# A change to a kernel

A Trainium2 kernel in raw Bass. Each change is traced through the code before it is run; then its result is given, and at the end why.

## The inputs

The reference program's inputs, by name, type and shape:

~~~text
x: float32 [8, 256, 256]
ctx_2048: float32 [8, 64, 256]
itok_Sx4_0_63: int32 [256, 4]
L0_xattn_desc_router: float32 [64, 256]
L0_xattn_W_q: float32 [256, 256]
L0_xattn_b_q: float32 [256]
L0_ffn_router_w: float32 [16, 256]
L0_ffn_e_bias: float32 [16]
L0_ffn_gate_up_proj: float32 [16, 192, 256]
L0_ffn_down_proj: float32 [16, 256, 96]
L0_ffn_shared_gate_w: float32 [96, 256]
L0_ffn_shared_up_w: float32 [96, 256]
L0_ffn_shared_down_w: float32 [256, 96]
L1_xattn_context_lens: int32 [1]
L1_xattn_Wq: float32 [256, 256]
L1_xattn_bq: float32 [256]
L1_xattn_gq: float32 [256]
L1_xattn_Wk: float32 [256, 256]
L1_xattn_bk: float32 [256]
L1_xattn_gk: float32 [256]
L1_xattn_Wv: float32 [256, 256]
L1_xattn_bv: float32 [256]
L1_xattn_Wk_img: float32 [256, 256]
L1_xattn_bk_img: float32 [256]
L1_xattn_gk_img: float32 [256]
L1_xattn_Wv_img: float32 [256, 256]
L1_xattn_bv_img: float32 [256]
L1_xattn_Wo: float32 [256, 256]
L1_xattn_bo: float32 [256]
L1_ffn_w_gate: float32 [8, 256]
L1_ffn_w1: float32 [8, 704, 256]
L1_ffn_w2: float32 [8, 256, 704]
L1_ffn_w3: float32 [8, 704, 256]
~~~

## The kernel

This version passes the check below. Parts that the changes do not touch are left out, as marked.

~~~python
import math
from contextlib import ExitStack
import numpy as np
import concourse.bass as bass
from concourse import mybir
F32 = mybir.dt.float32
BF16 = mybir.dt.bfloat16
I32 = mybir.dt.int32
ALU = mybir.AluOpType
ACT = mybir.ActivationFunctionType
AX = mybir.AxisListType
P = 128
B, S, D = 8, 256, 256
KD = D // P
NT = B * S // P
TB = S // P
NK = 64
TOPK_SETS = 4
E0, I0 = 16, 96
C0 = E0 * I0 // P + 1
E1, I1 = 8, 704
C1 = -(-I1 // P)
H, HD = 16, 16
NEG = -3.0e38
FOUND = 3.0e38
ROUND = 12582912.0
Q_IN = 128
Q_OUT = 65536.0
HALF1 = I1 // 2
W13 = 2 * I1
# ... lines 31 to 37 stand in the diff
    return [float(v) for v in c.convert(kind=np.polynomial.Polynomial).coef]
def program(nc, x_in, ctx_in, ctxT_in, itok_in, descT_in, wq0_in, bq0_in, rw0_in, ebias_in,
            gu0_in, dn0_in, wq1_in, bq1_in, gq1_in, wk1_in, bk1_in, gk1_in, wv1_in, bv1_in,
            wo1_in, bo1_in, wg1_in, wexp_in, out_rows):
    with ExitStack() as st:
        def sb(name, shape, dt=F32):
            return st.enter_context(nc.sbuf_tensor(name, shape, dt))
# ... lines 45 to 51 stand in the diff
            v = tensor[:, first:first + int(np.prod(shape))]
            names = "abcd"[:len(shape)]
            if len(shape) > 1:
                v = v.rearrange(f"p ({' '.join(names)}) -> p {' '.join(names)}",
# ... lines 56 to 62 stand in the diff
        kvar = view(wexp, 4096, B * NK // P)
        krst = view(wexp, 4100, B * NK // P)
        kdiag = view(wexp, 4608, B * NK // P, P)
# ... lines 66 to 74 left out
        negmask = view(wexp, 13568, TB, NK)
        hit = view(wexp, 13696, TB, NK)
# ... lines 77 to 81 left out
        sg0 = view(wexp, late + KD * GU0 + C0 * D, 2, 512)
        hm0 = view(wexp, late + KD * GU0 + C0 * D + 1024, 2, 512)
        h0 = view(wexp, late + KD * GU0 + C0 * D + 2048, 2, 512)
# ... lines 85 to 90 stand in the diff
        spread = arena[0:96, 1792:2560].bitcast(BF16)
        sc0 = view(arena, 2560, NT, E0)
        sel0 = view(arena, 2816, NT, E0 + 4)
# ... lines 94 to 96 left out
        shift = view(arena, 0, H * NK)
        probs = view(arena, 1024, H * NK)
        sqT = view(arena, 2048, 2, KD, S)
# ... lines 100 to 106 stand in the diff
        zz = view(arena, 1408, NT, E1)
        po = view(arena, 1536, NT, E1)
        keep = view(arena, 1664, NT, E1)
        slot = view(arena, 1792, NT, E1)
        cum = view(arena, 1920, 2, NT, E1)
        xt1 = view(arena, 0, 2, KD, P)
# ... lines 113 to 120 stand in the diff
        st6 = sb("st6", [P, TB, 6])
        mv = sb("mv", [P, TB, 2])
        mean = sb("mean", [P, NT])
        carrier = sb("carrier", [P, 1])
        ve = sb("ve", [P, NT])
        rstd = sb("rstd", [P, NT])
        mhalf = sb("mhalf", [P, 1])
        m8 = sb("m8", [P, NT, 8])
        t8 = sb("t8", [P, NT, 8])
# ... lines 130 to 143 stand in the diff
        kT = sb("kT", [P, KD, B * NK])
        vbd = sb("vbd", [P, B, H // 2, 2 * (HD + 1)])
# ... lines 146 to 148 left out
        rec1 = sb("rec1", [P, H])
        ssq = sb("ssq", [P, NT])
# ... lines 151 to 164 stand in the diff
            return ps[:, 512 * i:512 * (i + n)]
        a_exp, a_masked, a_max, a_mixed = sem("a_exp"), sem("a_masked"), sem("a_max"), sem("a_mixed")
        a_picked, a_rec, a_route, a_routed = sem("a_picked"), sem("a_rec"), sem("a_route"), sem("a_routed")
        a_scored, a_top, a_turned, a_wT = sem("a_scored"), sem("a_top"), sem("a_turned"), sem("a_wT")
        a_wts = sem("a_wts")
        b_c3, b_cT, b_down, b_hidden = sem("b_c3"), sem("b_cT"), sem("b_down"), sem("b_hidden")
        b_logits, b_max, b_prod, b_sig = sem("b_logits"), sem("b_max"), sem("b_prod"), sem("b_sig")
# ... lines 172 to 192 stand in the diff
        ln_stats, ln_turned, ln_var = sem("ln_stats"), sem("ln_turned"), sem("ln_var")
        pool_fill, pool_slot, pool_step = sem("pool_fill"), sem("pool_slot"), sem("pool_step")
# ... lines 195 to 202 stand in the diff
        def each(eng, n, lead, step, body):
            for i in range(lead):
                body(i, i)
            with eng.Fori(0, (n - lead) // step) as turn:
                for j in range(step):
                    body(turn * step + (lead + j), lead + j)
        block = st.enter_context(nc.Block())
        @block.sync
        def _(sp):
            x_v = x_in.rearrange("b (j p) d -> p (b j) d", p=P)
            half = NT // 2
            rows_v = out_rows.rearrange("(t p) d -> p t d", p=P)
# ... lines 215 to 221 left out
            for k in range(KD):
                for m, src in enumerate((wk1_in, wv1_in)):
                    sp.dma_start(wkv[:, k, m, :], src[k * P:(k + 1) * P, :]).then_inc(in_kv, 16)
                for r in range(2):
                    sp.dma_start(ctxT[:, k, :, r, :], ctxT_in[k * P:(k + 1) * P, :].rearrange(
                        "p (b n) -> p b n", b=B)).then_inc(in_kv, 16)
            for m, src in enumerate((bq1_in, gq1_in, bk1_in, gk1_in)):
                sp.dma_start(vecs[:, m, :], src).then_inc(in_kv, 16)
            sp.dma_start(bv_row, bv1_in.unsqueeze(0)).then_inc(in_kv, 16)
            sp.dma_start(rw0[:, :, :], rw0_in.rearrange("(k p) n -> p k n", p=P)).then_inc(in_rest, 16)
            sp.dma_start(ebias[:, :], ebias_in.partition_broadcast(P)).then_inc(in_rest, 16)
# ... lines 233 to 267 stand in the diff
            pool.memset(ident[:, :], 0.0).then_inc(pool_step, 1)
# ... lines 269 to 275 stand in the diff
                               base=0, pattern=[[-1, P]], channel_multiplier=1).then_inc(pool_step, 1)
            pool.affine_select(out=hmask[:, :], in_=hmask[:, :], compare_op=ALU.is_ge, fill=0.0,
                               base=0, pattern=[[-HD, H // 2]], channel_multiplier=1).then_inc(pool_step, 1)
            pool.wait_ge(pool_step, 7)
            pool.affine_select(out=hmask[:, :], in_=hmask[:, :], compare_op=ALU.is_ge, fill=0.0,
# ... lines 281 to 290 stand in the diff
            pool.wait_ge(pool_slot, 1)
            pool.affine_select(out=upper[:, :], in_=upper[:, :], compare_op=ALU.is_ge, fill=0.0,
                               base=-1, pattern=[[1, P]], channel_multiplier=-1).then_inc(pool_slot, 1)
# ... lines 294 to 302 left out
            pool.tensor_tensor(krst, kvar, mhalf[:, 0:1].broadcast_to([P, B * NK // P]), ALU.pow).then_inc(k_pow, 1)
# ... lines 304 to 306 left out
            for part in range(3):
                pool.wait_ge(pool_step, 10 + part)
# ... lines 309 to 316 stand in the diff
                for m in range(KD):
                    pool.tensor_tensor(
                        kbd[:, k % 2, m * 512:(m + 1) * 512].rearrange("p (h n) -> p h n", h=H // 2),
                        kT[:, m:m + 1, bass.ds(b * NK, NK)].broadcast_to([P, H // 2, NK]),
                        hmask[:, :].unsqueeze(2).broadcast_to([P, H // 2, NK]),
# ... lines 322 to 351 stand in the diff
                def one(b, k):
                    act.wait_ge(ln_turned, norm * B + b + 1)
                    act.activation(xnT[:, :, bass.ds(b * S, S)],
# ... lines 355 to 383 left out
            def silu_group(g, k):
                for c in range(C0):
# ... lines 386 to 388 left out
                        act.wait_ge(b_prod, i if c == 0 else i - 1)
# ... lines 390 to 396 stand in the diff
                    act.wait_ge(c_ssq, b - 1)
                for m in range(KD):
                    act.activation(sqT[:, k % 2, m, :], bank(2 + k % 2)[:, m * S:(m + 1) * S], ACT.Square,
                                   bias=vecs[:, 0, m:m + 1]).then_inc(c_sq, 1)
                    act.activation(xnT[:, m, bass.ds(b * S, S)], bank(2 + k % 2)[:, m * S:(m + 1) * S],
                                   ACT.Identity, bias=vecs[:, 0, m:m + 1]).then_inc(c_qT, 1)
# ... lines 403 to 414 left out
            def copy_probs(t, k):
                act.wait_ge(c_turned, t + 1)
                if k >= 2:
                    act.wait_ge(c_pv, t - 1)
                act.activation(pT[:, k % 2, :, :], bank(2, 2).rearrange("p (c n) -> p c n", c=8),
                               ACT.Copy).then_inc(c_pT, 1)
            def copy_att(t, k):
                act.wait_ge(c_attT, t + 1)
# ... lines 423 to 432 stand in the diff
            pick_tile(0, 0)
# ... lines 434 to 444 stand in the diff
                               scale=rstd[:, bass.ds(t, 1)]).then_inc(xr_rows, 1)
            def copy_slot_rows(i, k):
                act.wait_ge(d_xturned, i + 1)
# ... lines 448 to 466 left out
        def _(pe):
# ... lines 468 to 531 left out
            for b in range(B):
                pe.wait_ge(a_wT, b // 2 + 1)
                if b >= 2:
                    pe.wait_ge(x_new, TB * (b - 1))
                for j in range(TB):
                    t = b * TB + j
                    mm = pe.matmul(bank(6 + b % 2)[:, j * D:(j + 1) * D], wT[:, t * P:(t + 1) * P], ctx_sb[:, b, :],
# ... lines 539 to 545 stand in the diff
                for k in range(KD):
# ... lines 547 to 549 left out
            pe.wait_ge(in_ffn0, 48)
# ... lines 551 to 570 left out
            def ffn0_group(g, k):
                if k:
                    up0(g, 0, k)
                    down0(g - 1, C0 - 1, k)
                for c in range(C0 - 1):
                    if k or c >= 2:
                        pe.wait_ge(b_hidden, g * C0 + c - 1)
                    pe.matmul(bank(4 + c % 2), spread[:, c * P:(c + 1) * P], cT[:, bass.ds(g * 512, 512)],
                              start=True, stop=True).then_inc(b_spread, 1)
                    up0(g, c + 1, k)
                    down0(g, c, k)
# ... lines 582 to 605 left out
            def squares(b, k):
                pe.wait_ge(c_sq, b * KD + KD)
                for j in range(TB):
                    for m in range(KD):
                        mm = pe.matmul(bank(7)[:, bass.ds(b * TB + j, 1)], sqT[:, k % 2, m, j * P:(j + 1) * P],
                                       ones[:, 0:1], start=(m == 0), stop=(m == KD - 1))
                mm.then_inc(c_ssq, 1)
            def queries_squares(b, k):
# ... lines 614 to 620 stand in the diff
                pe.wait_ge(c_qt, t + 1)
                if k % TB == 0:
                    pe.wait_ge(c_kbd, t + KD)
                if k:
                    pe.wait_ge(c_shift, t)
# ... lines 626 to 644 left out
            def turn_att(t, k):
                pe.wait_ge(c_att, t + 1)
                if k:
                    pe.wait_ge(c_attTc, t)
                for m in range(KD):
                    mm = pe.transpose(bank(5)[:, m * P:(m + 1) * P], att[:, m * P:(m + 1) * P], ident[:, :])
                mm.then_inc(c_attT, 1)
            def project(t, k):
                pe.wait_ge(c_attTc, t + 1)
# ... lines 654 to 682 stand in the diff
            for t in range(NT):
                if t % TB == 0:
                    pe.wait_ge(ln_copied, 3 * B + t // TB + 1)
                for h in range(KD):
# ... lines 687 to 697 stand in the diff
                    pe.wait_ge(d_xt, i)
                for h in range(KD):
                    mm = pe.transpose(bank(7)[:, h * P:(h + 1) * P], xg[:, k % 2, h * P:(h + 1) * P], ident[:, :])
                mm.then_inc(d_xturned, 1)
# ... lines 702 to 732 left out
            def block_pe(i, k, more=True):
# ... lines 734 to 736 left out
                if more:
                    turn_slots(i + 1, k + 1)
# ... lines 739 to 747 stand in the diff
        @block.vector
        def _(dve):
            def stats(norm, b):
                dve.memset(carrier[:, :], 0.0)
                for j in range(TB):
                    dve.bn_stats(st6[:, j, :], x_sb[:, b * TB + j, :]).then_inc(ln_stats, 1)
                dve.wait_ge(ln_stats, (norm * B + b) * TB + TB)
                dve.memset(carrier[:, :], 0.0)
                for j in range(TB):
                    dve.bn_aggr(mv[:, j, :], st6[:, j, :]).then_inc(ln_mv, 1)
                dve.wait_ge(ln_mv, (norm * B + b) * TB + TB)
                dve.tensor_copy(mean[:, bass.ds(b * TB, TB)], mv[:, :, 0])
                dve.tensor_scalar(ve[:, bass.ds(b * TB, TB)], mv[:, :, 1], 1e-5, None,
                                  ALU.add).then_inc(ln_var, 1)
# ... lines 762 to 780 left out
            dve.wait_ge(in_x1, 16)
# ... lines 782 to 784 left out
            dve.wait_ge(in_itok, 16)
            dve.wait_ge(pool_step, 9)
# ... lines 787 to 799 stand in the diff
            dve.wait_ge(s_mask, 2 + TB * TOPK_SETS)
            def pick(b, k):
                dve.wait_ge(a_scored, 4 * (b // 4 + 1))
                pair = bass.ds(b * TB, TB)
                dve.tensor_tensor(ms[:, pair, :], bank(2, 2).rearrange("p (t n) -> p t n", t=NT)[:, pair, :],
                                  negmask, ALU.add).then_inc(a_masked, 1)
# ... lines 806 to 847 left out
            def mix_sets(b, k):
                dve.wait_ge(a_mixed, b + 1)
                for j in range(TB):
                    t = b * TB + j
                    dve.scalar_tensor_tensor(out=x_sb[:, t, :], in0=bank(6 + k % 2)[:, j * D:(j + 1) * D],
                                             scalar=recs[:, bass.ds(t, 1)], in1=x_sb[:, t, :],
                                             op0=ALU.mult, op1=ALU.add).then_inc(x_new, 1)
                dve.wait_ge(x_new, b * TB + TB)
                stats(1, b)
# ... lines 857 to 863 stand in the diff
            dve.memset(arena[:, 1024:1792], 0.0).then_inc(b_step, 1)
            dve.wait_ge(b_sig, 1)
            dve.tensor_tensor(sel0[:, :, 0:E0], sc0, ebias[:, :].unsqueeze(1).broadcast_to([P, NT, E0]),
                              ALU.add).then_inc(b_step, 1)
# ... lines 868 to 889 left out
            dve.tensor_tensor(res0, cw0, c3[:, :, 0:E0], ALU.subtract).then_inc(b_step, 1)
            dve.wait_ge(b_step, 10)
# ... lines 892 to 898 stand in the diff
                    dve.tensor_tensor(hm0[0:rows_, c % 2, :], sg0[0:rows_, c % 2, :], bank(2 + c % 2)[0:rows_, :],
                                      ALU.mult).then_inc(b_prod, 1)
                    if k or c >= 2:
                        dve.wait_ge(b_down, i if c == 0 else i - 1)
                    dve.wait_ge(b_prod, i + 1)
                    if c < C0 - 1:
                        dve.wait_ge(b_spread, g * (C0 - 1) + c + 1)
# ... lines 906 to 924 stand in the diff
            def centre(t, k):
                dve.wait_ge(c_scores, t + 1)
                s = bank(0, 2).rearrange("p (h n) -> p h n", h=H)
                dve.tensor_reduce(mx1[:, :], s, AX.X, ALU.max).then_inc(c_max, 1)
                dve.wait_ge(c_max, t + 1)
# ... lines 930 to 933 left out
            def divide(t, k):
# ... lines 935 to 938 left out
                if k:
                    dve.wait_ge(c_attT, t)
                dve.tensor_tensor(att.rearrange("p (h n) -> p h n", h=H), v[:, :, 0:HD],
                                  rec1[:, :].unsqueeze(2).broadcast_to([P, H, HD]), ALU.mult).then_inc(c_att, 1)
            def add_att(t, k):
                dve.wait_ge(c_proj, t + 1)
# ... lines 945 to 964 stand in the diff
            rows(3)
            done = [0]
            def step(instruction):
                instruction.then_inc(d_step, 1)
                done[0] += 1
# ... lines 970 to 987 stand in the diff
            dve.wait_ge(d_max, NT)
            dve.tensor_tensor(keep, key, over_experts(m8[:, :, 1]), ALU.is_ge).then_inc(kept, 1)
            dve.wait_ge(kept, 1)
# ... lines 991 to 1021 left out
            step(dve.tensor_tensor(nb, upto, nb, ALU.subtract))
            step(dve.tensor_scalar(nb, nb, float(P), 1.0, ALU.mult, ALU.add))
            step(dve.tensor_tensor(slot, slot, nb.unsqueeze(1).broadcast_to([P, NT, E1]), ALU.add))
# ... lines 1025 to 1061 stand in the diff
                if k:
                    dve.wait_ge(d_turned, i)
                dve.tensor_tensor(h1.rearrange("p (a n) -> p a n", a=2),
                                  sg1.rearrange("p (a n) -> p a n", a=2),
                                  bank(2, 2).rearrange("p (a n) -> p a n", a=2)[:, :, 0:HALF1],
# ... lines 1067 to 1073 stand in the diff
def kernel(**inputs):
    import concourse.bacc as _bacc
    from concourse.bass_utils import run_bass_kernel_spmd as _run
    g = {name: np.asarray(a) for name, a in inputs.items()}
    gu, dn = g["L0_ffn_gate_up_proj"], g["L0_ffn_down_proj"]
# ... lines 1079 to 1087 left out
    wexp = np.zeros((P, E1, WE), w1.dtype)
# ... lines 1089 to 1112 left out
    args.append(nc.dram_tensor("out_rows", ((NT + 1) * P, D), F32, kind="ExternalOutput").ap())
    program(nc, *args)
    return _run(nc, [feed], core_ids=[0]).results[0]["out_rows"][0:NT * P].reshape(B, S, D)
~~~

## The check

Each version is built for the chip and then run in the instruction-level simulator with its race detector on. The run must end, and the outputs must be finite and agree with the reference within bounds. A version can fail by a data race, a semaphore race, a deadlock, NaN or inf, wrong values, a read of memory that it has not written, or a refusal by the build. The simulator fills memory that was never written with NaN and refuses most reads of bytes that still belong to an earlier tile.

## Change 1, to the kernel above

~~~diff
--- before.py
+++ after.py
@@ -31,7 +31,8 @@
 WE = KD * W13 + C1 * D
 TOP1 = 2
 NBLK = (TOP1 * NT * P - E1) // P + E1
-XW = D + 4
+NSRC = TOP1 * NT
+RING = 8
 def exp_coefficients(degree=8):
     z = np.linspace(-1, 0, 4001)
     c = np.polynomial.chebyshev.Chebyshev.fit(z, np.exp(z), degree, domain=[-1, 0])
@@ -45,7 +46,7 @@
         def sem(name):
             return st.enter_context(nc.semaphore(name))
         x_sb = sb("x_sb", [P, NT, D])
-        xmem = sb("xmem", [P, NT * XW])
+        xmem = sb("xmem", [P, NT * D])
         wexp = sb("wexp", [P, E1 * WE])
         arena = sb("arena", [P, 4224])
         def view(tensor, first, *shape):
@@ -56,7 +57,7 @@
                                 **dict(zip(names[:-1], shape)))
             return v
         xnT = view(xmem, 0, KD, NT * P)
-        xr = view(xmem, 0, NT, XW)
+        xr = view(xmem, 0, NT, D)
         ctxT = view(wexp, 0, KD, B, 2, NK)
         wkv = view(wexp, 2048, KD, 2, D)
         ksq = view(wexp, 3072, KD, B * NK)
@@ -85,6 +86,7 @@
         last = 7 * WE
         kbd = view(wexp, last, 2, 1024)
         pT = view(wexp, last + 2048, 2, 8, P)
+        bo_rows = view(wexp, last + 4096, D)
         xn = view(arena, 0, 2, TB, D)
         cT = arena[0:96, 0:1024].bitcast(BF16)
         c3 = arena[:, 1024:1792].bitcast(BF16).rearrange("p (t c) -> p t c", t=NT)
@@ -100,7 +102,7 @@
         qt = view(arena, 3072, 2, KD, P)
         att = view(arena, 3584, D)
         attT = view(arena, 3840, KD, P)
-        filler = view(arena, 1024, XW)
+        filler = view(arena, 1024, D)
         li = view(arena, 1024, NT, E1)
         sh = view(arena, 1152, NT, E1)
         key = view(arena, 1280, NT, E1)
@@ -113,8 +115,10 @@
         sg1 = view(arena, 512, I1)
         h1 = view(arena, 1216, I1)
         hT = view(arena, 2176, C1, P)
-        xg = view(arena, 2944, 2, XW)
-        yb = view(arena, 3464, 2, D)
+        xg = view(arena, 2944, 2, D)
+        yb = view(arena, 3456, 2, D)
+        onehot = view(arena, 2176, RING, P)
+        placed = view(arena, 3200, RING, 2 * NBLK)
         ident = sb("ident", [P, P])
         identb = sb("identb", [P, P], BF16)
         ones = sb("ones", [P, P])
@@ -130,14 +134,13 @@
         negm = sb("negm", [P, NT])
         sums = sb("sums", [P, NT])
         recs = sb("recs", [P, NT])
-        iota64 = sb("iota64", [P, NK])
+        iota = sb("iota", [P, P])
         itok = sb("itok", [P, TB, TOPK_SETS], I32)
         bq0 = sb("bq0", [P, KD])
         rw0 = sb("rw0", [P, KD, E0])
         ebias = sb("ebias", [P, E0])
         wq1 = sb("wq1", [P, KD, D])
         wo1 = sb("wo1", [P, KD, D])
-        bo_row = sb("bo_row", [1, D])
         vecs = sb("vecs", [P, 4, KD])
         gg = sb("gg", [P, KD])
         wg1 = sb("wg1", [P, KD, E1])
@@ -151,14 +154,19 @@
         rq = sb("rq", [P, NT])
         nmr = sb("nmr", [P, NT])
         small8 = sb("small8", [P, 3, E1])
-        slot_i = sb("slot_i", [P, 2, NT], I32)
+        place = sb("place", [P, 2, NT])
+        column = sb("column", [P, 2, NT])
+        inblock = sb("inblock", [P, 2, NT])
+        rowval = sb("rowval", [P, 2, NT])
+        weight = sb("weight", [P, 2, NT])
         upper = sb("upper", [P, P])
-        slotno = sb("slotno", [P, NBLK])
+        token = sb("token", [P, NT])
+        norow = sb("norow", [P, 1])
+        slot_w = sb("slot_w", [P, NBLK])
+        slot_row = sb("slot_row", [P, NBLK], I32)
         blkno = sb("blkno", [P, NBLK])
         blk = sb("blk", [P, NBLK])
         blk_i = sb("blk_i", [P, NBLK], I32)
-        wb = sb("wb", [P, 2])
-        row_i = sb("row_i", [P, 2], I32)
         m1 = sb("m1", [P, NT])
         ps = st.enter_context(nc.psum_tensor("ps", [P, 8 * 512], F32))
         def bank(i, n=1):
@@ -172,21 +180,22 @@
         b_silu, b_spread, b_step, b_turned = sem("b_silu"), sem("b_spread"), sem("b_step"), sem("b_turned")
         b_up = sem("b_up")
         blk_ready, counted, fill_done, gg_ready = sem("blk_ready"), sem("counted"), sem("fill_done"), sem("gg_ready")
-        kept, logits_done, res_done, rest_done = sem("kept"), sem("logits_done"), sem("res_done"), sem("rest_done")
-        scattered, slot_ready = sem("scattered"), sem("slot_ready")
-        c_att, c_attT, c_attTc, c_kbd = sem("c_att"), sem("c_attT"), sem("c_attTc"), sem("c_kbd")
-        c_max, c_pT, c_probs, c_proj = sem("c_max"), sem("c_pT"), sem("c_probs"), sem("c_proj")
-        c_pv, c_q, c_qT, c_qt = sem("c_pv"), sem("c_q"), sem("c_qT"), sem("c_qt")
-        c_rec, c_rq, c_scores, c_shift = sem("c_rec"), sem("c_rq"), sem("c_scores"), sem("c_shift")
-        c_sq, c_ssq, c_turned, c_var = sem("c_sq"), sem("c_ssq"), sem("c_turned"), sem("c_var")
+        kept, res_done, rest_done, slots_known = sem("kept"), sem("res_done"), sem("rest_done"), sem("slots_known")
+        xn_stored = sem("xn_stored")
+        c_att, c_attT, c_attTc, c_biased = sem("c_att"), sem("c_attT"), sem("c_attTc"), sem("c_biased")
+        c_kbd, c_max, c_pT, c_probs = sem("c_kbd"), sem("c_max"), sem("c_pT"), sem("c_probs")
+        c_proj, c_pv, c_q, c_qT = sem("c_proj"), sem("c_pv"), sem("c_q"), sem("c_qT")
+        c_qt, c_rec, c_rq, c_scores = sem("c_qt"), sem("c_rec"), sem("c_rq"), sem("c_scores")
+        c_shift, c_sq, c_ssq, c_turned = sem("c_shift"), sem("c_sq"), sem("c_ssq"), sem("c_turned")
+        c_var = sem("c_var")
         d_added, d_down, d_hT, d_hidden = sem("d_added"), sem("d_down"), sem("d_hT"), sem("d_hidden")
-        d_logits, d_max, d_silu, d_step = sem("d_logits"), sem("d_max"), sem("d_silu"), sem("d_step")
-        d_turned, d_up, d_weight, d_wstep = sem("d_turned"), sem("d_up"), sem("d_weight"), sem("d_wstep")
+        d_logits, d_max, d_onehot, d_placed = sem("d_logits"), sem("d_max"), sem("d_onehot"), sem("d_placed")
+        d_silu, d_step, d_turned, d_up = sem("d_silu"), sem("d_step"), sem("d_turned"), sem("d_up")
         d_xt, d_xturned, d_y = sem("d_xt"), sem("d_xturned"), sem("d_y")
         dve_const = sem("dve_const")
-        in_ctx, in_exp0, in_exp7, in_ffn0 = sem("in_ctx"), sem("in_exp0"), sem("in_exp7"), sem("in_ffn0")
-        in_itok, in_kv, in_rest, in_set0 = sem("in_itok"), sem("in_kv"), sem("in_rest"), sem("in_set0")
-        in_x0, in_x1 = sem("in_x0"), sem("in_x1")
+        in_bo, in_ctx, in_exp0, in_exp7 = sem("in_bo"), sem("in_ctx"), sem("in_exp0"), sem("in_exp7")
+        in_ffn0, in_itok, in_kv, in_rest = sem("in_ffn0"), sem("in_itok"), sem("in_kv"), sem("in_rest")
+        in_set0, in_x0, in_x1 = sem("in_set0"), sem("in_x0"), sem("in_x1")
         k_copied, k_diag, k_pow, k_psum = sem("k_copied"), sem("k_diag"), sem("k_pow"), sem("k_psum")
         k_scaled, k_spread, k_sum, k_var = sem("k_scaled"), sem("k_spread"), sem("k_sum"), sem("k_var")
         ln_copied, ln_mv, ln_rows, ln_rstd = sem("ln_copied"), sem("ln_mv"), sem("ln_rows"), sem("ln_rstd")
@@ -195,8 +204,8 @@
         s_mask = sem("s_mask")
         v_psum, v_ready = sem("v_psum"), sem("v_ready")
         x_new = sem("x_new")
-        xr_extra, xr_id, xr_rows, xr_shift = sem("xr_extra"), sem("xr_id"), sem("xr_rows"), sem("xr_shift")
-        slots_x = nc.dram_tensor("slots_x", (NBLK, P, XW), F32, kind="Internal").ap()
+        xr_rows, xr_shift = sem("xr_rows"), sem("xr_shift")
+        xn_rows = nc.dram_tensor("xn_rows", ((NT + 1) * P, D), F32, kind="Internal").ap()
         xg_in = [sem("xg_in0"), sem("xg_in1")]
         XA, XB, XC = NT, NT + NT // 2, 2 * NT + NT // 2
         NG = NT // 4
@@ -233,35 +242,31 @@
             for k in range(KD):
                 sp.dma_start(gu0[:, k, :], gu0_in[k * P:(k + 1) * P, :]).then_inc(in_ffn0, 16)
             sp.dma_start(dn0, dn0_in).then_inc(in_ffn0, 16)
-            sp.dma_start(bo_row[:, :], bo1_in.unsqueeze(0)).then_inc(in_rest, 16)
             sp.dma_start(wq1[:, :, :], wq1_in.rearrange("(k p) n -> p k n", p=P)).then_inc(in_rest, 16)
             sp.dma_start(wo1[:, :, :], wo1_in.rearrange("(k p) n -> p k n", p=P)).then_inc(in_rest, 16)
             sp.dma_start(wg1[:, :, :], wg1_in.rearrange("(k p) n -> p k n", p=P)).then_inc(in_rest, 16)
-            sp.wait_ge(pool_fill, 2)
-            sp.dma_start(slots_x.rearrange("b p n -> p b n"),
-                         filler.unsqueeze(1).broadcast_to([P, NBLK, XW])).then_inc(fill_done, 16)
-            sp.dma_start(rows_v[:, NT, :], filler[:, 0:D]).then_inc(rest_done, 16)
+            xn_v = xn_rows.rearrange("(t p) d -> p t d", p=P)
+            sp.wait_ge(pool_fill, 1)
+            sp.dma_start(xn_v[:, NT, :], filler).then_inc(fill_done, 16)
+            sp.dma_start(rows_v[:, NT, :], filler).then_inc(rest_done, 16)
             sp.wait_ge(x_new, XA)
             sp.wait_ge(v_ready, 2 * B)
             for e in range(5):
                 sp.dma_start(wexp[:, e * WE:(e + 1) * WE], wexp_in[:, e, :]).then_inc(in_exp0, 16)
             sp.wait_ge(b_down, 4 * C0)
+            sp.dma_start(bo_rows, bo1_in.partition_broadcast(P)).then_inc(in_bo, 16)
             for e in range(5, 7):
                 sp.dma_start(wexp[:, e * WE:(e + 1) * WE], wexp_in[:, e, :]).then_inc(in_exp0, 16)
             sp.wait_ge(x_new, XC)
             sp.dma_start(wexp[:, last:last + WE], wexp_in[:, 7, :]).then_inc(in_exp7, 16)
             sp.dma_start(rows_v[:, 0:NT, :], x_sb[:, :, :]).then_inc(res_done, 16)
-            def load_slots(i, k):
-                if k >= 2:
-                    sp.wait_ge(d_weight, (i - 1) * 2)
-                    sp.wait_ge(d_xturned, i - 1)
-                sp.dma_start(xg[:, k % 2, :], slots_x[i, :, :]).then_inc(xg_in[k % 2], 16)
-            sp.wait_ge(scattered, 16 * 2 * NT)
-            each(sp, NBLK - 1, 2, 2, load_slots)
-            load_slots(NBLK - 1, 2)
+            for q in range(NT // 4):
+                sp.wait_ge(xr_rows, 4 * (q + 1))
+                sp.dma_start(xn_v[:, 4 * q:4 * (q + 1), :], xr[:, 4 * q:4 * (q + 1), :]).then_inc(xn_stored, 16)
             sp.wait_ge(rest_done, 16)
             sp.wait_ge(fill_done, 16)
             sp.wait_ge(res_done, 16)
+            sp.wait_ge(xn_stored, 16 * NT // 4)
             sp.wait_ge(d_added, 16 * NBLK)
         @block.gpsimd
         def _(pool):
@@ -269,7 +274,7 @@
             pool.memset(ones[:, :], 1.0).then_inc(pool_step, 1)
             pool.memset(hmask[:, :], 1.0).then_inc(pool_step, 1)
             pool.memset(mhalf[:, :], -0.5).then_inc(pool_step, 1)
-            pool.iota(iota64[:, :], [[1, NK]], base=0, channel_multiplier=0,
+            pool.iota(iota[:, :], [[1, P]], base=0, channel_multiplier=0,
                       allow_small_or_imprecise_dtypes=True).then_inc(pool_step, 1)
             pool.wait_ge(pool_step, 5)
             pool.affine_select(out=ident[:, :], in_=ident[:, :], compare_op=ALU.not_equal, fill=1.0,
@@ -281,10 +286,10 @@
                                base=HD - 1, pattern=[[HD, H // 2]], channel_multiplier=-1).then_inc(pool_step, 1)
             pool.tensor_copy(identb[:, :], ident[:, :]).then_inc(pool_step, 1)
             pool.memset(filler, 0.0).then_inc(pool_fill, 1)
-            pool.wait_ge(pool_fill, 1)
-            pool.iota(filler[:, D:D + 1].bitcast(I32), [[0, 1]], base=NT * P, channel_multiplier=1).then_inc(pool_fill, 1)
             pool.memset(upper[:, :], 1.0).then_inc(pool_slot, 1)
-            pool.iota(slotno[:, :], [[P, NBLK]], base=0, channel_multiplier=1,
+            pool.iota(token[:, :], [[P, NT]], base=-NT * P, channel_multiplier=1,
+                      allow_small_or_imprecise_dtypes=True).then_inc(pool_slot, 1)
+            pool.iota(norow[:, :], [[0, 1]], base=NT * P, channel_multiplier=1,
                       allow_small_or_imprecise_dtypes=True).then_inc(pool_slot, 1)
             pool.iota(blkno[:, :], [[1, NBLK]], base=0, channel_multiplier=0,
                       allow_small_or_imprecise_dtypes=True).then_inc(pool_slot, 1)
@@ -309,8 +314,6 @@
                 pool.affine_select(out=v, in_=v, compare_op=ALU.not_equal, fill=1.0, base=-32 * part,
                                    pattern=[[-1, E0], [0, I0]], channel_multiplier=1).then_inc(pool_step, 1)
             power(2)
-            pool.wait_ge(c_var, 1)
-            pool.tensor_tensor(rq[:, :], ssq[:, :], mhalf[:, 0:1].broadcast_to([P, NT]), ALU.pow).then_inc(c_rq, 1)
             def diagonal(b, k):
                 if k >= 2:
                     pool.wait_ge(c_scores, (b - 1) * TB)
@@ -322,30 +325,44 @@
                         ALU.mult).then_inc(c_kbd, 1)
             pool.wait_ge(x_new, XB)
             pool.wait_ge(k_scaled, KD)
-            each(pool, B, 2, 2, diagonal)
+            for b in range(2):
+                diagonal(b, b)
+            pool.wait_ge(in_bo, 16)
+            def add_bias(b, k):
+                pool.wait_ge(ln_rows, 2 * B + b + 1)
+                o = x_sb[:, bass.ds(b * TB, TB), :]
+                pool.tensor_tensor(o, o, bo_rows.unsqueeze(1).broadcast_to([P, TB, D]), ALU.add).then_inc(c_biased, 1)
+            each(pool, B, 0, 2, add_bias)
+            pool.wait_ge(c_var, 1)
+            pool.tensor_tensor(rq[:, :], ssq[:, :], mhalf[:, 0:1].broadcast_to([P, NT]), ALU.pow).then_inc(c_rq, 1)
+            with pool.Fori(1, B // 2) as pair:
+                for k in range(2):
+                    diagonal(pair * 2 + k, 2 + k)
             power(3)
-            pool.wait_ge(logits_done, 1)
-            pool.iota(xr[:, :, D].bitcast(I32), [[P, NT]], base=0, channel_multiplier=1).then_inc(xr_id, 1)
-            pool.wait_ge(fill_done, 16)
-            pool.wait_ge(slot_ready, 2)
-            pool.wait_ge(xr_extra, 3)
-            pool.wait_ge(xr_id, 1)
-            for t in range(NT):
-                pool.wait_ge(xr_rows, t + 1)
-                for w in range(2):
-                    pool.indirect_dma_start(
-                        out=slots_x.rearrange("b p n -> (b p) n"),
-                        out_offset=bass.IndirectOffsetOnAxis(ap=slot_i[:, w, t:t + 1], axis=0),
-                        in_=xr[:, t, :], in_offset=None).then_inc(scattered, 16)
-            pool.wait_ge(res_done, 16)
-            pool.wait_ge(rest_done, 16)
-            for i in range(NBLK):
+            def fetch(i):
+                if i >= 2:
+                    pool.wait_ge(d_xturned, i - 1)
+                pool.indirect_dma_start(
+                    out=xg[:, i % 2, :], out_offset=None, in_=xn_rows,
+                    in_offset=bass.IndirectOffsetOnAxis(ap=slot_row[:, i:i + 1], axis=0)).then_inc(xg_in[i % 2], 16)
+            def add_rows(i):
                 pool.wait_ge(d_y, i + 1)
                 if i:
                     pool.wait_ge(d_added, 16 * i)
                 pool.indirect_dma_start(
-                    out=out_rows, out_offset=bass.IndirectOffsetOnAxis(ap=row_i[:, i % 2:i % 2 + 1], axis=0),
+                    out=out_rows, out_offset=bass.IndirectOffsetOnAxis(ap=slot_row[:, i:i + 1], axis=0),
                     in_=yb[:, i % 2, :], in_offset=None, compute_op=ALU.add).then_inc(d_added, 16)
+            pool.wait_ge(fill_done, 16)
+            pool.wait_ge(xn_stored, 16 * NT // 4)
+            pool.wait_ge(slots_known, 2)
+            for i in range(4):
+                fetch(i)
+            pool.wait_ge(res_done, 16)
+            pool.wait_ge(rest_done, 16)
+            for i in range(NBLK):
+                add_rows(i)
+                if i + 4 < NBLK:
+                    fetch(i + 4)
         @block.scalar
         def _(act):
             def copy_rows(norm):
@@ -390,7 +407,7 @@
                     act.activation(sg0[0:rows, c % 2, :], bank(c % 2)[0:rows, :], ACT.Silu).then_inc(b_silu, 1)
             each(act, NG, 1, 1, silu_group)
             copy_rows(2)
-            act.wait_ge(in_rest, 16 * 6)
+            act.wait_ge(in_rest, 16 * 5)
             def queries(b, k):
                 act.wait_ge(c_q, b + 1)
                 if k >= 2:
@@ -423,10 +440,10 @@
                 act.activation(attT, bank(5)[:, 0:D].rearrange("p (k n) -> p k n", k=KD), ACT.Copy).then_inc(c_attTc, 1)
             act.wait_ge(c_qT, B * KD)
             def softmax_tile(t, k, more=True):
+                if k >= 2:
+                    copy_att(t - 2, k - 2)
                 if k >= 1:
                     copy_probs(t - 1, k - 1)
-                if k >= 2:
-                    copy_att(t - 2, k - 2)
                 if more:
                     pick_tile(t + 1, k + 1)
                 exp_scores(t, k)
@@ -434,11 +451,11 @@
             each(act, NT - 4, 4, 4, softmax_tile)
             for t in range(NT - 4, NT):
                 softmax_tile(t, 4 + t % 4, t < NT - 1)
+            copy_att(NT - 2, 2)
             copy_probs(NT - 1, 3)
-            copy_att(NT - 2, 2)
             copy_att(NT - 1, 3)
             copy_rows(3)
-            act.wait_ge(logits_done, 1)
+            act.wait_ge(d_logits, 1)
             act.wait_ge(xr_shift, 1)
             with act.Fori(0, NT) as t:
                 act.activation(xr[:, t, 0:D], x_sb[:, t, :], ACT.Identity, bias=nmr[:, bass.ds(t, 1)],
@@ -539,7 +556,7 @@
                                    start=True, stop=True)
                 mm.then_inc(a_mixed, 1)
             turn_rows(1)
-            pe.wait_ge(in_rest, 16 * 6)
+            pe.wait_ge(in_rest, 16 * 5)
             for t in range(NT):
                 if t % TB == 0:
                     pe.wait_ge(ln_copied, B + t // TB + 1)
@@ -614,7 +631,7 @@
                 queries(b, k)
                 if k >= 1:
                     squares(b - 1, k - 1)
-            pe.wait_ge(in_rest, 16 * 6)
+            pe.wait_ge(in_rest, 16 * 5)
             each(pe, B, 2, 2, queries_squares)
             squares(B - 1, 1)
             def scores(t, k):
@@ -654,29 +671,29 @@
                 if k:
                     pe.wait_ge(x_new, t + XB)
                 for m in range(KD):
-                    pe.matmul(bank(6)[:, 0:D], attT[:, m, :], wo1[:, m, :], start=(m == 0), stop=False)
-                pe.matmul(bank(6)[:, 0:D], ones[0:1, :], bo_row[:, :], start=False, stop=True).then_inc(c_proj, 1)
+                    mm = pe.matmul(bank(6)[:, 0:D], attT[:, m, :], wo1[:, m, :], start=(m == 0), stop=(m == KD - 1))
+                mm.then_inc(c_proj, 1)
             def attend(t, k, base=None, at_tile=0):
                 b0 = 0 if base is None else base
                 if k < NT:
                     scores(t, k)
+                if k >= 2:
+                    turn_att(t - 2, k - 2)
                 if k >= 1:
                     turn_probs(t - 1, k - 1)
                 if k >= 2:
-                    turn_att(t - 2, k - 2)
+                    project(t - 2, k - 2)
                 if k >= 1:
                     values(t - 1, k - 1, b0 + (at_tile - 1) // TB)
-                if k >= 2:
-                    project(t - 2, k - 2)
             for t in range(4):
                 attend(t, t, 0, t)
             with pe.Fori(0, B // 2 - 1) as pair:
                 for j in range(4):
                     attend(pair * 4 + (4 + j), 4 + j, pair * 2 + 2, j)
+            turn_att(NT - 2, 2)
             turn_probs(NT - 1, 3)
-            turn_att(NT - 2, 2)
+            project(NT - 2, 2)
             values(NT - 1, 3, B - 1)
-            project(NT - 2, 2)
             turn_att(NT - 1, 3)
             project(NT - 1, 3)
             turn_rows(3)
@@ -687,11 +704,18 @@
                     mm = pe.matmul(bank(6)[:, t * E1:(t + 1) * E1], xnT[:, h, t * P:(t + 1) * P], wg1[:, h, :],
                                    start=(h == 0), stop=(h == KD - 1))
             mm.then_inc(d_logits, 1)
-            pe.wait_ge(pool_slot, 4)
+            pe.wait_ge(pool_slot, 5)
             pe.wait_ge(kept, 1)
             pe.matmul(bank(4)[:, 0:NT * E1], upper[:, :], keep.rearrange("p t e -> p (t e)"), start=True, stop=True)
             pe.matmul(bank(5)[:, 0:NT * E1], ones[:, :], keep.rearrange("p t e -> p (t e)"),
                       start=True, stop=True).then_inc(counted, 1)
+            def spread_slots(n, k, last_one=False):
+                pe.wait_ge(d_onehot, n + 1)
+                pe.matmul(bank(6)[:, 0:2 * NBLK], onehot[:, k % RING, :], placed[:, k % RING, :],
+                          start=(k == 0), stop=last_one).then_inc(d_placed, 1)
+            each(pe, NSRC - RING, RING, RING, spread_slots)
+            for n in range(NSRC - RING, NSRC):
+                spread_slots(n, n, n == NSRC - 1)
             def turn_slots(i, k):
                 pe.wait_ge(xg_in[k % 2], ((i // 2) * 16 if isinstance(i, int) else (i - k % 2) * 8) + 16)
                 if k:
@@ -739,9 +763,8 @@
                 turn_hidden(i, k)
             pe.wait_ge(in_exp0, 16 * 7)
             pe.wait_ge(in_exp7, 16)
+            turn_slots(0, 0)
             pe.wait_ge(blk_ready, 1)
-            pe.wait_ge(slot_ready, 2)
-            turn_slots(0, 0)
             each(pe, NBLK - 1, 2, 2, block_pe)
             block_pe(NBLK - 1, 2, False)
             down1(NBLK - 1, 2, expert_of(NBLK - 1))
@@ -787,13 +810,13 @@
             dve.tensor_copy(hit[:, 0, 0:TB * TOPK_SETS], itok[:, :, :].rearrange("p j k -> p (j k)")).then_inc(s_mask, 1)
             dve.wait_ge(s_mask, 1)
             for j in range(TB):
-                dve.tensor_scalar(negmask[:, j, :], iota64[:, :], hit[:, 0, j * TOPK_SETS:j * TOPK_SETS + 1], None,
+                dve.tensor_scalar(negmask[:, j, :], iota[:, 0:NK], hit[:, 0, j * TOPK_SETS:j * TOPK_SETS + 1], None,
                                   ALU.is_equal).then_inc(s_mask, 1)
             for n in range(1, TOPK_SETS):
                 dve.wait_ge(s_mask, 1 + TB * n)
                 for j in range(TB):
                     o = j * TOPK_SETS + n
-                    dve.scalar_tensor_tensor(out=negmask[:, j, :], in0=iota64[:, :], scalar=hit[:, 0, o:o + 1],
+                    dve.scalar_tensor_tensor(out=negmask[:, j, :], in0=iota[:, 0:NK], scalar=hit[:, 0, o:o + 1],
                                              in1=negmask[:, j, :], op0=ALU.is_equal, op1=ALU.max).then_inc(s_mask, 1)
             dve.wait_ge(s_mask, 1 + TB * TOPK_SETS)
             dve.tensor_scalar(negmask, negmask, 1.0, -NEG, ALU.subtract, ALU.mult).then_inc(s_mask, 1)
@@ -857,7 +880,7 @@
             each(dve, B, 0, 2, mix_sets)
             rows(1)
             dve.wait_ge(ln_turned, 2 * B)
-            dve.wait_ge(in_rest, 16 * 6)
+            dve.wait_ge(in_rest, 16 * 5)
             dve.memset(sel0[:, :, E0:E0 + 4], NEG).then_inc(b_step, 1)
             dve.wait_ge(fill_done, 16)
             dve.wait_ge(rest_done, 16)
@@ -892,7 +915,15 @@
             dve.tensor_copy(c3[:, :, 32:32 + E0], res0).then_inc(b_c3, 1)
             dve.wait_ge(b_c3, 2)
             dve.tensor_tensor(c3[:, :, 64:64 + E0], res0, c3[:, :, 32:32 + E0], ALU.subtract).then_inc(b_c3, 1)
+            def add_ffn0(g):
+                dve.wait_ge(b_down, g * C0 + C0)
+                for j in range(2):
+                    t = g * 4 + j * 2
+                    o = x_sb[:, bass.ds(t, 2), :].rearrange("p t d -> p (t d)")
+                    dve.tensor_tensor(o, o, bank(6 + j), ALU.add).then_inc(x_new, 1)
             def ffn0_group(g, k):
+                if k:
+                    add_ffn0(g - 1)
                 for c in range(C0):
                     i, rows_ = g * C0 + c, P if c < C0 - 1 else I0
                     dve.wait_ge(b_silu, i + 1)
@@ -906,19 +937,14 @@
                         dve.tensor_tensor(h0[:, c % 2, :], hm0[:, c % 2, :], bank(4 + c % 2), ALU.mult).then_inc(b_hidden, 1)
                     else:
                         dve.tensor_copy(h0[0:rows_, c % 2, :], hm0[0:rows_, c % 2, :]).then_inc(b_hidden, 1)
-            def add_ffn0(g):
-                dve.wait_ge(b_down, g * C0 + C0)
-                for j in range(2):
-                    t = g * 4 + j * 2
-                    o = x_sb[:, bass.ds(t, 2), :].rearrange("p t d -> p (t d)")
-                    dve.tensor_tensor(o, o, bank(6 + j), ALU.add).then_inc(x_new, 1)
-                dve.wait_ge(x_new, g * 2 + XA + 2)
-                for j in range(2):
-                    stats(2, g * 2 + j)
-            def group_and_sums(g, k):
-                ffn0_group(g, k)
-                add_ffn0(g)
-            each(dve, NG, 1, 1, group_and_sums)
+                    if k and c in (1, 3):
+                        dve.wait_ge(x_new, g * 2 + XA)
+                        stats(2, g * 2 - 2 + c // 2)
+            each(dve, NG, 1, 1, ffn0_group)
+            add_ffn0(NG - 1)
+            dve.wait_ge(x_new, XB)
+            for b in range(B - 2, B):
+                stats(2, b)
             rows(2)
             dve.wait_ge(c_ssq, B)
             dve.tensor_scalar(ssq[:, :], bank(7)[:, 0:NT], HD / D, HD * 1e-6, ALU.mult, ALU.add).then_inc(c_var, 1)
@@ -945,20 +971,23 @@
                 dve.tensor_tensor(x_sb[:, t, :], x_sb[:, t, :], bank(6)[:, 0:D], ALU.add).then_inc(x_new, 1)
             def attend(t, k, b0, j):
                 centre(t, k)
+                if k >= 2:
+                    add_att(t - 2, k - 2)
                 if k >= 1:
                     divide(t - 1, k - 1)
                 if k >= 2:
-                    add_att(t - 2, k - 2)
                     if k % TB == 1:
                         dve.wait_ge(x_new, t - 2 + XB + 1)
                         stats(3, b0 + (j - 2) // TB)
             for t in range(4):
+                if t == 2:
+                    dve.wait_ge(c_biased, B)
                 attend(t, t, 0, t)
             with dve.Fori(0, B // 2 - 1) as pair:
                 for j in range(4):
                     attend(pair * 4 + (4 + j), 4 + j, pair * 2 + 2, j)
+            add_att(NT - 2, 2)
             divide(NT - 1, 3)
-            add_att(NT - 2, 2)
             add_att(NT - 1, 3)
             dve.wait_ge(x_new, XC)
             stats(3, B - 1)
@@ -970,18 +999,17 @@
                 dve.wait_ge(d_step, done[0])
             def over_experts(a):
                 return a.unsqueeze(2).broadcast_to([P, NT, E1])
+            dve.scalar_tensor_tensor(out=nmr[:, :], in0=mean[:, :], scalar=-1.0, in1=rstd[:, :],
+                                     op0=ALU.mult, op1=ALU.mult).then_inc(xr_shift, 1)
             dve.wait_ge(d_logits, 1)
             logits = bank(6)[:, 0:NT * E1].rearrange("p (t e) -> p t e", t=NT)
             step(dve.tensor_scalar(li, logits, float(Q_IN), ROUND, ALU.mult, ALU.add))
-            dve.sem_inc(logits_done, 1)
-            dve.scalar_tensor_tensor(out=nmr[:, :], in0=mean[:, :], scalar=-1.0, in1=rstd[:, :],
-                                     op0=ALU.mult, op1=ALU.mult).then_inc(xr_shift, 1)
             step(dve.tensor_scalar(li, li, ROUND, None, ALU.subtract))
             step(dve.tensor_reduce(m1[:, :], li, AX.X, ALU.max))
             step(dve.tensor_tensor(sh, li, over_experts(m1[:, :]), ALU.subtract))
             step(dve.tensor_scalar(sh, sh, -float(Q_IN), None, ALU.max))
             step(dve.scalar_tensor_tensor(out=key, in0=sh, scalar=float(E1),
-                                          in1=iota64[:, 0:E1].unsqueeze(1).broadcast_to([P, NT, E1]),
+                                          in1=iota[:, 0:E1].unsqueeze(1).broadcast_to([P, NT, E1]),
                                           op0=ALU.mult, op1=ALU.subtract))
             for t in range(NT):
                 dve.max(m8[:, t, :], key[:, t, :]).then_inc(d_max, 1)
@@ -1025,37 +1053,47 @@
             step(dve.tensor_tensor(slot, slot, keep, ALU.mult))
             step(dve.tensor_reduce(m1[:, :], slot, AX.X, ALU.max))
             step(dve.tensor_reduce(sums[:, :], slot, AX.X, ALU.add))
-            step(dve.tensor_tensor(sums[:, :], sums[:, :], m1[:, :], ALU.subtract))
-            step(dve.tensor_tensor(slot, slot, over_experts(m1[:, :]), ALU.is_equal))
-            dve.tensor_scalar(slot_i[:, 0, :], m1[:, :], -1.0, None, ALU.add).then_inc(slot_ready, 1)
-            dve.tensor_scalar(slot_i[:, 1, :], sums[:, :], -1.0, None, ALU.add).then_inc(slot_ready, 1)
+            dve.tensor_tensor(slot, slot, over_experts(m1[:, :]), ALU.is_equal)
+            dve.tensor_scalar(place[:, 0, :], m1[:, :], -1.0, None, ALU.add)
+            step(dve.scalar_tensor_tensor(out=place[:, 1, :], in0=sums[:, :], scalar=-1.0, in1=m1[:, :],
+                                          op0=ALU.add, op1=ALU.subtract))
+            dve.tensor_scalar(column[:, :, :], place[:, :, :], 1.0 / P, -0.498, ALU.mult, ALU.add)
             step(dve.tensor_tensor(slot, slot, po, ALU.mult))
-            step(dve.tensor_reduce(recs[:, :], slot, AX.X, ALU.add))
+            dve.tensor_reduce(weight[:, 0, :], slot, AX.X, ALU.add)
+            dve.tensor_scalar(column[:, :, :], column[:, :, :], ROUND, None, ALU.add)
             step(dve.tensor_tensor(po, po, slot, ALU.subtract))
-            dve.tensor_scalar(xr[:, :, D + 3], m1[:, :], -1.0, None, ALU.add).then_inc(xr_extra, 1)
-            dve.tensor_reduce(xr[:, :, D + 1], po, AX.X, ALU.add).then_inc(xr_extra, 1)
-            dve.wait_ge(xr_extra, 2)
-            dve.tensor_tensor(xr[:, :, D + 2], recs[:, :], xr[:, :, D + 1], ALU.subtract).then_inc(xr_extra, 1)
+            dve.tensor_reduce(weight[:, 1, :], po, AX.X, ALU.add)
+            step(dve.tensor_scalar(column[:, :, :], column[:, :, :], ROUND, None, ALU.subtract))
+            step(dve.scalar_tensor_tensor(out=inblock[:, :, :], in0=column[:, :, :], scalar=-float(P),
+                                          in1=place[:, :, :], op0=ALU.mult, op1=ALU.add))
+            dve.wait_ge(pool_slot, 5)
+            step(dve.tensor_tensor(rowval[:, :, :], token[:, :].unsqueeze(1).broadcast_to([P, 2, NT]),
+                                   inblock[:, :, :], ALU.subtract))
+            def of_pair(a, n):
+                return a[:, :, :].rearrange("p w t -> p (w t)")[:, bass.ds(n, 1)]
+            def place_pair(n, k):
+                if k >= RING:
+                    dve.wait_ge(d_placed, n - (RING - 1))
+                dve.tensor_scalar(onehot[:, k % RING, :], iota[:, :], of_pair(inblock, n), None, ALU.is_equal)
+                for m, a in enumerate((rowval, weight)):
+                    o = dve.tensor_scalar(placed[:, k % RING, m * NBLK:(m + 1) * NBLK], blkno[:, :], of_pair(column, n),
+                                          of_pair(a, n), ALU.is_equal, ALU.mult)
+                o.then_inc(d_onehot, 1)
+            each(dve, NSRC, RING, RING, place_pair)
+            dve.wait_ge(d_placed, NSRC)
+            dve.tensor_scalar(slot_row[:, :], bank(6)[:, 0:NBLK], norow[:, 0:1], None, ALU.add).then_inc(slots_known, 1)
+            dve.tensor_copy(slot_w[:, :], bank(6)[:, NBLK:2 * NBLK]).then_inc(slots_known, 1)
             step(dve.tensor_scalar(blk[:, :], blkno[:, :], upto[:, 0:1], None, ALU.is_ge))
             for e in range(1, E1 - 1):
                 step(dve.scalar_tensor_tensor(out=blk[:, :], in0=blkno[:, :], scalar=upto[:, e:e + 1], in1=blk[:, :],
                                               op0=ALU.is_ge, op1=ALU.add))
             dve.tensor_scalar(blk_i[:, :], blk[:, :], float(WE), None, ALU.mult).then_inc(blk_ready, 1)
-            dve.wait_ge(pool_slot, 4)
-            def weigh(i, k):
-                dve.wait_ge(xg_in[k % 2], ((i // 2) * 16 if isinstance(i, int) else (i - k % 2) * 8) + 16)
-                dve.tensor_scalar(wb[:, k % 2:k % 2 + 1], xg[:, k % 2, D + 3:D + 4], slotno[:, bass.ds(i, 1)],
-                                  xg[:, k % 2, D + 2:D + 3], ALU.is_equal, ALU.mult).then_inc(d_wstep, 1)
+            dve.wait_ge(slots_known, 2)
+            def weighted(i, k):
+                dve.wait_ge(d_down, i + 1)
                 if k >= 2:
                     dve.wait_ge(d_added, (i - 1) * 16)
-                dve.wait_ge(d_wstep, i + 1)
-                dve.tensor_tensor(wb[:, k % 2:k % 2 + 1], wb[:, k % 2:k % 2 + 1], xg[:, k % 2, D + 1:D + 2],
-                                  ALU.add).then_inc(d_weight, 1)
-                dve.tensor_copy(row_i[:, k % 2:k % 2 + 1], xg[:, k % 2, D:D + 1].bitcast(I32)).then_inc(d_weight, 1)
-            def weighted(i, k):
-                dve.wait_ge(d_down, i + 1)
-                dve.wait_ge(d_weight, i * 2 + 2)
-                dve.tensor_scalar(yb[:, k % 2, :], bank(6)[:, 0:D], wb[:, k % 2:k % 2 + 1], None,
+                dve.tensor_scalar(yb[:, k % 2, :], bank(6)[:, 0:D], slot_w[:, bass.ds(i, 1)], None,
                                   ALU.mult).then_inc(d_y, 1)
             def block_dve(i, k):
                 dve.wait_ge(d_silu, i + 1)
@@ -1067,7 +1105,6 @@
                                   ALU.mult).then_inc(d_hidden, 1)
                 if k:
                     weighted(i - 1, k - 1)
-                weigh(i, k)
             each(dve, NBLK - 1, 2, 2, block_dve)
             block_dve(NBLK - 1, 2)
             weighted(NBLK - 1, 2)
~~~

### Trace

**1. The hunks in order.**
- Constants: `XW` goes; `NSRC` = 32 and `RING` = 8 come. `NBLK` = 39.
- `xmem` and `xr` shrink to `NT * D`. `bo_rows` is placed at `last + 4096`, and `filler` is D wide.
- `xg`, `yb`, `onehot` and `placed` are laid out in `arena`. `iota64` becomes `iota` [P, P]. `place`, `column`, `inblock`, `rowval`, `weight`, `token`, `norow`, `slot_w` and `slot_row` are new.
- Semaphores: `in_bo`, `c_biased`, `d_onehot`, `d_placed`, `slots_known`, `xn_stored` are new. DRAM `slots_x` becomes `xn_rows`.
- SP: `bo_rows` load, `xn_rows` stores; `load_slots` is removed.
- Pool: iotas, `add_bias`, later `rq`, `fetch`/`add_rows`; the scatter is removed.
- ACT, PE, DVE: attention order changes, `in_rest` goes 6 to 5, `add_ffn0` and its stats are delayed, `spread_slots`/`place_pair` are added, and `turn_slots(0, 0)` moves before `blk_ready`.

**2. Layout.** `WE` = 2·1408 + 6·256 = 4352. `bo_rows` spans `last`+4096 to +4352, exactly the end of `wexp`; `pT` ends at +4096. `xnT` needs 2·2048 = 4096 and `xmem` has 4096. In `arena`: `cum` ends at 2176, `onehot` is 2176–3200, `placed` is 3200–3824 (8·78), `xg` is 2944–3456, `yb` is 3456–3968, below 4224. The named tensors shrink overall, since `bo_row`, `slot_i`, `slotno` and the `xmem` tail outweigh the additions.

**3. `in_rest`.** Remaining increments are `rw0`, `ebias`, `wq1`, `wo1`, `wg1`: five. The printed waits all read `16 * 5`. This closes.

**4. `bo_rows`.** Does its load overwrite layer-0 data? SP waits `b_down, 4 * C0` = 52, the last down product, so weights and hidden rows there have been consumed. Pool waits `in_bo, 16`. The region is overwritten by expert 7 only after `x_new, XC`; DVE reaches that after `dve.wait_ge(c_biased, B)` at `t == 2`, so Pool's reads are over.

**5. `add_bias`.** It rewrites `x_sb` after `ln_rows >= 2*B + b + 1`. The statistics of norm 2 precede `rows(2)` on DVE. The increment of `ln_rows` is in omitted lines; the printed neighbours `ln_turned` and `ln_copied` count `norm * B + b + 1`, the same form. `add_att(0)` first runs inside `attend(2)`, behind `c_biased` = 8. No printed line contradicts the order.

**6. Pool order.** Could `rq` after `add_bias` lock up? `diagonal(0)` and `(1)` need only `x_new, XB` and `k_scaled`. `add_bias` needs `rows(2)`, and `c_var` needs `c_ssq`; neither needs a later Pool instruction. The loop gives b = 2..7; b = 2 waits `c_scores` 2, while PE's tiles 0–3 need `c_kbd` up to 4, already given. Tile 4 needs 6, from `diagonal(2)`.

**7. Delayed layer-0 sums.** For g = 1, `add_ffn0(0)` waits `b_down` 13. PE issues `down0(0, 12)` after `up0(1, 0)`, and its hidden input was made in DVE's previous group. `x_new` becomes 18 and the wait in the group is `2 + XA` = 18. Stats run for b = 0 at c = 1 and b = 1 at c = 3; g = 3 gives 4 and 5; the tail waits 24 and does 6 and 7. The `ln_stats` counts stay in order.

**8. Attention order, middle tile t = 6.** PE: scores(6), turn_att(4), turn_probs(5), project(4), values(5). DVE: centre(6), add_att(4), divide(5). ACT: copy_att(4), copy_probs(5), exp(6). turn_att(4) needs divide(4), from DVE's tile 5. project(4) needs copy_att(4), first on ACT. add_att(4) needs project(4), and divide(5) needs values(5), which follows it. exp(6) needs centre(6), which comes first on DVE. No cycle appears. `copy_att` has no printed wait on `c_proj`: can it overwrite `attT` while project(3) reads? turn_att(4) is issued after project(3), and the Trainium skill's TensorE page states that matmuls complete in program order, so `c_attT` covers it. The tail keeps project(14) before turn_att(15).

**9. Routing arithmetic.** `place[1] = (sums - 1) - m1` is the second slot. `column` rounds place/128 − 0.498: remainder 0 gives c − 0.498, remainder 127 gives c + 0.494, both c. `rowval` = token − 2048 − inblock; adding `norow` = 2048 + p at p = inblock gives the token. An empty slot gives 2048 + p, the zero row. Each (partition, block) receives at most one contribution, so the sums are exact small integers.

**10. Unwaited DVE instructions.** The Trainium skill's Vector page warns that a read straight after a write may be stale. The `slot` comparison is covered by the `place[:, 1]` step; the first `column` by the `slot * po` step; `column + ROUND` and `weight[0]` by the `po` step; `weight[1]` by the next. Each reader sits after a wait on a later instruction of the in-order queue. `rowval` is stepped too.

**11. Ring.** DVE n = 0..7 has no wait; n = 8 waits `d_placed` 1; n = 31 waits 24, the completion of n = 23 in the same slot. `d_onehot` rises once per pair, after all three writes. PE runs 0–7, then two turns for 8–23, then 24–31; `start` is true only at k = 0, because loop k values are 8–15. Bank 6 held the logits, read by the first step before any `d_onehot`. The results are read after `d_placed` = 32.

**12. Bank 6 and arena reuse.** Could down1(0) overwrite bank 6 before `slot_w` is copied? PE waits `blk_ready`, which DVE issues afterwards. The earlier `turn_slots(0, 0)` uses bank 7; ACT then writes `xt1` at 0–512, whose `xn` reader was PE's earlier turn_rows(3), while routing data begins at 1024. `sg1` at 512–1216 needs the up product after `blk_ready`. Gathers into `xg` wait `slots_known, 2`, after every read of `onehot` and `placed`.

**13. Row store.** ACT writes `xr` after `d_logits`, the last read of `xnT`, and after `xr_shift`. SP stores four groups on `xr_rows` 4, 8, 12, 16. Pool waits `xn_stored` 64 and `fill_done` 16, full counts.

**14. Fetch pipeline.** fetch(2) waits `d_xturned` 1 and fetch(3) waits 2; PE reaches these with blocks 0 and 1 loaded. After add_rows(0), fetch(4) waits 3, from turn_slots(2) in block 1. Last: add_rows(34), fetch(38) waits 37. Two gathers on one `xg_in` never overlap, because the earlier block must already be turned. `yb` reuse waits `d_added, (i - 1) * 16`. Indices within one scatter-add are unique, as the DMA page requires: a block belongs to one expert, and empty rows differ by p.

**15. Operands and constants.** `pool_slot` now totals five, and PE and DVE wait 5. `iota` is filled under `pool_step`. Pool touches no PSUM. The two pointer scalars in `placed` are both fp32.

**16. Weighing.** The riskiest new access is Pool's in-place update of `x_sb` between rows(2) and add_att. It is closed by `ln_rows` on one side (its increment unprinted) and `c_biased` on the other. The ring and bank 6 reuse are closed by `d_placed` and `blk_ready`. No fault was found, so the version is expected to pass.

Verdict before the run: it passes the check (chance of passing: 85 in 100).

### Result

The version failed with a data race.

~~~text
RaceCondition: Single-core race (core 0)
WRITE(arena) without proper synchronization with prior op READ(arena) that updates d_added to 32, but this WRITE only waited on d_added >= 16. The prior op is SDMA packets on SWDGE queue 0 (qPoolDynamic) engines 0,1,2,3,4,5,6,7,8,9,10,11,12,13,14,15 (#6 on engine 0).
Prior Instruction I-408 :  PL DMACopy out=[dt.float32@out_rows_set:[[256, 2176], [1, 256]]] in=[dt.float32@arena_set+3712:[[4224, 128], [1, 256]], dt.int32@slot_row_set+1:[[39, 128], [1, 1]], R[Pool_last_index_406]] queue=qPoolDynamic mode=Copy oob_is_err=True cce_op=AluOpType.add single_packet=False ant_dge_precooked=False  update:S[d_added]+=16
Current Instruction I-5275 : DVE TensorScalarPtr out=[dt.float32@arena_set+3712:[[4224, 128], [1, 256]]] in=[dt.float32@ps_set+3072:[[4096, 128], [1, 256]], dt.float32@slot_w_set:R[DVE_tmp_5280][[39, 128], [1, 1]]] op0=AluOpType.mult reverse0=False op1=AluOpType.bypass reverse1=False apply_transpose=False is_tensor_scalar_addr=False is_scalar_tensor_tensor=False is_tensor_tensor_scan=False negate_second_output=False  update:S[d_y]++1
~~~

## Trying a fix

The message names a DVE write at `arena` offset 3712, which is `yb[:, 1, :]` (3456 + 256), racing with the scatter of `slot_row` column 1, whose completion brings `d_added` to 32. The DVE had waited only for 16.

`block_dve` calls `weighted(i - 1, k - 1)`. Loop turns see k = 2 and 3, so `weighted` gets 1 and 2. Its guard `if k >= 2` skips every odd block: `weighted(3, 1)` inherits only the 16 that `weighted(2, 2)` waited for.

The old `weigh(i, k)` received k undelayed; change 1 moved its guard unchanged into the delayed `weighted`. Step 14 overlooked this. The guard must admit k = 1, including `weighted(37, 1)` in the tail. The other printed delayed calls keep loop k high enough for their guards.

~~~diff
--- before.py
+++ after.py
@@ -1092,5 +1092,5 @@
             def weighted(i, k):
                 dve.wait_ge(d_down, i + 1)
-                if k >= 2:
+                if k:
                     dve.wait_ge(d_added, (i - 1) * 16)
                 dve.tensor_scalar(yb[:, k % 2, :], bank(6)[:, 0:D], slot_w[:, bass.ds(i, 1)], None,
~~~

Each `weighted(i)` from i = 1 now waits for scatter i - 2 to finish reading its half of `yb`; `weighted(1, 1)` waits for zero and `weighted(3, 1)` for 32. Pool issues scatter i - 2 after `fetch(i + 1)`, which needs `d_xturned` i, given by PE in block i - 2, so no deadlock follows. Scatters are chained by their own `d_added` waits, so the counts are ordered. The remaining risk is a later fault that this race hid. Chance of passing: 90 in 100.

The patched version passed the check.

The run confirms the guard as the cause; the patched version was not run on a chip. The patch cures the fault: blocks 1 to 38 take the wait, which for block 1 is zero. It gives up no part of the change. "The guard must admit k = 1" is too strong: a `d_added` wait in `block_dve` before the call would serve too. For i = 38 there is no `fetch(39)`; scatter 36 follows `fetch(38)`.

## Why change 1 failed

A compute engine may rewrite a buffer that a DMA reads only once that read is known complete, as by that DMA's full completion count, waited for by the engine itself or by something that its write is ordered after; the Trainium skill's DMA page makes this semaphore the ordering available. Before the change, `weigh(3, 3)` made the DVE wait for the count 32 one trip before `weighted(3, 1)` wrote. On a chip, block 3's rows could replace block 1's in the accumulate (not run).

The trace in hindsight. Step 14 went wrong at "`yb` reuse waits `d_added, (i - 1) * 16`". It quoted the wait without its guard and assumed that every reuse took it. The loop was traced for Pool and PE, but `each(dve, NBLK - 1, 2, 2, block_dve)` was not run by hand with both arguments.

The removed `weigh` was not listed with its waits either, so the trace did not ask which later write had leaned on them.

No other wait closes the pair: the message says that the write had waited only for 16. `fetch(3)` is issued before any `add_rows` and `fetch(4)` after `add_rows(0)` alone, and no printed line makes `d_down` for block 3 wait for the end of `add_rows(1)`; the first lines of `block_pe` are left out. Step 16 then ranked `x_sb` as the riskiest access and missed this one.

To carry over. When a wait guarded by a peeled-trip index moves to a helper that is called with another value of that index, run the peeled trips, the first two loop turns and the tail with the values that the helper gets, and check that this wait or another covers every trip that reuses the buffer.
